# A change to a kernel

A Trainium2 kernel in raw Bass. Each change is traced through the code before it is run; then its result is given, and at the end why.

## The inputs

From the reference program:

~~~python
kernel_name = 'mk_early_fusion_embed_d1_tok_img1024_r4_794f15'
~~~

The reference program's inputs, by name, type and shape:

~~~text
x: float32 [16, 3, 96, 96]
x_txt: int32 [16, 32]
L0_tok_W: float32 [256, 768]
L0_tok_b: float32 [256]
L0_txt_weight_l: float32 [32000, 128]
L0_txt_weight_r: float32 [128, 256]
L0_attn_W_q: float32 [256, 1024]
L0_attn_W_k: float32 [256, 1024]
L0_attn_W_v: float32 [256, 1024]
L0_attn_W_gate: float32 [256, 1024]
L0_attn_b_gate: float32 [1024]
L0_attn_W_o: float32 [1024, 256]
L0_ffn_Wg: float32 [256, 8]
L0_ffn_W1: float32 [8, 256, 512]
L0_ffn_b1: float32 [8, 512]
L0_ffn_W2: float32 [8, 512, 256]
L0_ffn_b2: float32 [8, 256]
~~~

## The kernel

This version passes the check below. Parts that the changes do not touch are left out, as marked.

~~~python
from contextlib import ExitStack
import numpy as np
import concourse.bass as bass
from concourse import mybir
F32 = mybir.dt.float32
F32R = mybir.dt.float32r
I32 = mybir.dt.int32
U32 = mybir.dt.uint32
ALU = mybir.AluOpType
ACT = mybir.ActivationFunctionType
AX_X = mybir.AxisListType.X
P = 128
B, NP, NT = 16, 36, 32
T = NP + NT
TOK = B * T
D, PD = 256, 768
KE = 128
VOCAB = 32000
H, DK = 16, 64
HP = H // 2
E, FH = 8, 512
DC, PC, FC = D // P, PD // P, FH // P
HALF = TOK // 2
GB = 4
G = B // GB
GT = GB * T
HB = B // 2
U_LIMIT = 1e25
LN_EPS = 1e-5
MATS = 3
GATE, KEY, QUERY = range(MATS)
WA = MATS * DC * P
WG = WA + 1 + DC * P
VW = 2 * P
WV = DC * VW
VT = -(-TOK // P)
VC = -(-VT // 2)
VTAIL = TOK - (VT - 1) * P
IT = HP // 2
def score_parts(g):
    end, at, parts = GT * (g + 1), 0, []
# ... lines 42 to 56 left out
BN = -(-TOK // P)
OPB = (0, 1, 2, 3, 5, 4)
OW = D + E
LG = slice(P, P + E)
# ... lines 61 to 65 left out
def build(nc, x_idx, patches, w_tok, b_tok, w_l, w_r, w_attn, w_v, w_o, w_ot, w_gate, w_1, w_2, b_1, b_2, out, xrows, yrows):
    with ExitStack() as ctx:
        def sem(name):
            return ctx.enter_context(nc.semaphore(name))
        cursor = [16512]
        def sb(name, shape, dt=F32, at=None):
            c = cursor if at is None else at
            t = nc.alloc_sbuf_tensor_at(name, shape, dt, offset=c[0])
            c[0] += -(-int(np.prod(shape[1:])) * 4 // 32) * 32
            assert c[0] <= nc.sbuf_usable_end
            return t
        hT = sb("hT", [P, DC, TOK])
        at_xn = cursor[0]
        xnhi = sb("xnhi", [P, DC, TOK], F32R)
        xnlo = sb("xnlo", [P, DC, TOK], F32R)
        start_o = cursor[0]
        oT = sb("oT", [P, HP, TOK])
        wo = sb("wo", [P, HP, OW])
        end_o = cursor[0]
        causal = sb("causal", [P, sum(PW)])
        first = sb("first", [P, HALF])
        ident = sb("ident", [P, P])
        mean_w = sb("mean_w", [P, P])
        ones = sb("ones", [P, 1])
        eps = sb("eps", [P, 1])
        warm = sb("warm", [P, 1])
# ... lines 92 to 97 stand in the diff
        own = sb("own", [P, DC, P + E])
        tri = sb("tri", [P, P], F32R)
        ones_m = sb("ones_m", [P, P], F32R)
        expert_no = sb("expert_no", [P, RT, PICKS, E])
        steps = sb("steps", [P, E, BN])
# ... lines 103 to 115 left out
        before = sb("before", [P, E])
# ... lines 117 to 123 left out
        gath = sb("gath", [P, G, KE])
        gT = sb("gT", [P, B * NT])
        wr = sb("wr", [P, D])
        cursor[0] = max(cursor[0], start_w + E * WF * 4)
        start = cursor[0]
        u_g = sb("u_g", [P, TOK])
        U = sb("U", [P, TOK])
        invU = sb("invU", [P, TOK])
# ... lines 132 to 138 stand in the diff
        pb_end = cursor[0]
        start_hi = (nc.sbuf_usable_end - E * WF * 4) // 32 * 32
        assert pb_end <= start_hi
        w1hi = nc.alloc_sbuf_tensor_at("w1hi", [P, E, WF], F32R, offset=start_hi)
        cursor[0] = start_hi
        wraw = [sb(f"wraw{i}", [P, WA + 1]) for i in range(2)]
        bneg = [sb(f"bneg{i}", [P, 1]) for i in range(2)]
        whi = [sb(f"whi{i}", [P, MATS, DC, P], F32R) for i in range(2)]
        wlo = [sb(f"wlo{i}", [P, MATS, DC, P], F32R) for i in range(2)]
        wv = sb("wv", [P, DC, VW])
        wvhi = sb("wvhi", [P, DC, VW], F32R)
        wvlo = sb("wvlo", [P, DC, VW], F32R)
# ... lines 151 to 190 left out
        xg = [sb(f"xg{i}", [P, D], at=over) for i in range(XG)]
        xthi = [sb(f"xthi{i}", [P, D], F32R, at=over) for i in range(2)]
        xtlo = [sb(f"xtlo{i}", [P, D], F32R, at=over) for i in range(2)]
        hb = [sb(f"hb{i}", [P, FH], at=over) for i in range(2)]
# ... lines 195 to 201 stand in the diff
        gk = [sb(f"gk{i}", [P, TOK], at=over) for i in range(2)]
        gv = [sb(f"gv{i}", [P, TOK], at=over) for i in range(2)]
        head_sum = sb("head_sum", [P, P], at=over)
        gw = sb("gw", [P, WG], at=over)
        gneg = sb("gneg", [P, 1], at=over)
        assert over[0] <= pb_end
        assert cursor[0] <= nc.sbuf_usable_end, cursor[0]
        ps = ctx.enter_context(nc.psum_tensor("ps", [P, 8, 512], F32))
        def slot(k, n=GT):
            return ps[:, 2 * k:2 * k + 2, 0:n]
        def half(t, c, lead=()):
            return t[(slice(None),) + lead + (slice(c * HALF, (c + 1) * HALF),)].rearrange(
# ... lines 214 to 226 stand in the diff
            return ps[:, OPB[r % len(OPB)], LG]
        def token0(r):
            return min(r * P, TOK - P)
        def last_group(r):
            return (token0(r) + P - 1) // GT
        s_idx_in, s_idx, s_gath = sem("s_idx_in"), sem("s_idx"), sem("s_gath")
        s_emb_in = [sem(f"s_emb_in{i}") for i in range(EP + 1)]
        s_wr, s_wo, s_wg = sem("s_wr"), sem("s_wo"), sem("s_wg")
# ... lines 235 to 242 stand in the diff
        s_uok, s_qraw, s_a, s_qa = sem("s_uok"), sem("s_qraw"), sem("s_a"), sem("s_qa")
        s_vmm, s_vev, s_pmm, s_p, s_omm, s_o = (sem(n) for n in ("s_vmm", "s_vev", "s_pmm", "s_p", "s_omm", "s_o"))
        s_wv, s_wvhi, s_wvlo = sem("s_wv"), sem("s_wvhi"), sem("s_wvlo")
        s_okcol, s_okmm, s_ok, s_way = sem("s_okcol"), sem("s_okmm"), sem("s_ok"), sem("s_way")
        s_op, s_mom, s_std2, s_shift, s_norm, s_hrow = (
            sem(n) for n in ("s_op", "s_mom", "s_std2", "s_shift", "s_norm", "s_hrow"))
        s_pick, s_prev, s_count, s_ranked = (sem(n) for n in ("s_pick", "s_prev", "s_count", "s_ranked"))
        s_wot, s_gmean, s_own, s_wogmm, s_wog = (sem(n) for n in ("s_wot", "s_gmean", "s_own", "s_wogmm", "s_wog"))
        s_xrows, s_out = sem("s_xrows"), sem("s_out")
        s_yin, s_comb = [sem(f"s_yin{i}") for i in range(len(COMB))], sem("s_comb")
        s_scat = [sem(f"s_scat{i}") for i in range(NY)]
        s_prob, s_exps, s_share, s_place, s_entry, s_tabmm, s_owner, s_tab = (
            sem(n) for n in ("s_prob", "s_exps", "s_share", "s_place", "s_entry", "s_tabmm", "s_owner", "s_tab"))
        s_w1, s_w2, s_bias, s_w1hi, s_w1lo, s_xthi = (
            sem(n) for n in ("s_w1", "s_w2", "s_bias", "s_w1hi", "s_w1lo", "s_xthi"))
        s_gx = [sem(f"s_gx{i}") for i in range(XG)]
        s_tx, s_xt, s_up, s_hb, s_th, s_hr, s_dn, s_yb = (
            sem(n) for n in ("s_tx", "s_xt", "s_up", "s_hb", "s_th", "s_hr", "s_dn", "s_yb"))
        s_gw, s_gset, s_gproj, s_gread, s_gterm, s_gbc, s_gdone = (
            sem(n) for n in ("s_gw", "s_gset", "s_gproj", "s_gread", "s_gterm", "s_gbc", "s_gdone"))
        s_link, s_link2, s_first, s_causal = sem("s_link"), sem("s_link2"), sem("s_first"), sem("s_causal")
        block = ctx.enter_context(nc.Block())
        def early(n, count):
            return isinstance(n, int) and n < count
# ... lines 267 to 277 left out
        def _(sp):
            sp.dma_start(idx_i[:], x_idx).then_inc(s_idx_in, 16)
            for i in range(EP):
                k = slice(i * PC // EP, (i + 1) * PC // EP)
                sp.dma_start(wtok[:, k], w_tok[:, k]).then_inc(s_emb_in[i], 16)
                sp.dma_start(pt[:, 0, k], patches[0, :, k]).then_inc(s_emb_in[i], 16)
                if i == 0:
                    sp.dma_start(wr[:], w_r).then_inc(s_wr, 16)
# ... lines 286 to 295 stand in the diff
                sp.dma_start(wo[:, :, o:o + P], w_o[:, :, m * P:(m + 1) * P]).then_inc(s_wo, 16)
            sp.dma_start(b1[:], b_1).then_inc(s_bias, 16)
            def load_value_weights(k):
                sp.wait_ge(s_wvlo, k)
                sp.dma_start(wv[:], w_v[k]).then_inc(s_wv, 16)
            load_value_weights(1)
# ... lines 302 to 307 stand in the diff
                    load_value_weights(k + 1)
                for e in (hp - 1,) if hp < HP - 1 else (hp - 1, hp):
                    sp.dma_start(w1[:, e], w_1[:, e]).then_inc(s_w1, 16)
            sp.wait_ge(s_ok, 1)
            in_range = sp.value_load(ok_sum[0:1, 0:1], min_val=0, max_val=P)
            with sp.If(in_range < P):
                with sp.Fori(0, HP) as hp:
                    sp.wait_ge(s_gdone, hp + 1)
                    sp.dma_start(gw[:], w_attn[bass.ds(hp, 1)].rearrange("o p n -> (o p) n")
                                 ).then_inc(s_gw, 16)
            sp.wait_ge(s_way, 1)
            sp.wait_ge(s_o, 4 * HP)
            sp.dma_start(w2[:], w_2).then_inc(s_w2, 16)
            sp.dma_start(b2[:], b_2.to_broadcast([P, E * D])).then_inc(s_bias, 16)
            for r in range(RT):
                sp.wait_ge(s_norm, r + 1)
                p0 = DUP if r == RT - 1 else 0
                for i in range(PICKS):
                    at = i * TOK + token0(r)
                    sp.dma_start(xrows[at + p0:at + P], xrow[p0:P, r]).then_inc(s_xrows, 16)
            sp.wait_ge(s_xrows, 16 * PICKS * RT)
            for i in range(NY):
                sp.wait_ge(s_scat[i], 16 * len(range(i, NB, NY)))
# ... lines 331 to 336 left out
            for n, (r0, r1) in enumerate(COMB):
                sp.wait_ge(s_comb, n + 1)
# ... lines 339 to 341 left out
                else:
                    sp.dma_start(out[r0 * P:TOK], yin[DUP:P, 1, r0]).then_inc(s_out, 16)
            sp.wait_ge(s_out, 16 * len(COMB))
        def three(pe, outs, pairs):
            for n, dst in enumerate(outs):
                for i, (shi, slo, mhi, mlo) in enumerate(pairs):
                    pe.matmul(dst, slo, mhi[n], start=(i == 0), stop=False)
                    pe.matmul(dst, shi, mlo[n], start=False, stop=False)
                    last = pe.matmul(dst, shi, mhi[n], start=False, stop=(i == len(pairs) - 1))
# ... lines 351 to 358 stand in the diff
                        pe.wait_ge(s_emb_in[EP], 16)
# ... lines 360 to 429 stand in the diff
                    first_values(2 + mat)
            def first_values(j):
                if j >= 2:
                    pe.wait_ge(s_vev, j - 1)
                value_tiles(j, 4 + j % 2)
            def value_tiles(j, bank):
                for q in range(2 if j < VC - 1 else 1):
                    r = 2 * j + q
                    w = P if r < VT - 1 else VTAIL
                    tok = slice(r * P, r * P + w)
# ... lines 440 to 445 left out
            def values(k, j):
                pe.wait_ge(s_wvlo, k + 1)
                pe.wait_ge(s_vev, VC * k + j)
                value_tiles(j, 6)
            def pair_scores(a, par, g, bank=4):
                pe.wait_ge(s_qa, 2 * a + 1 + g // 2)
# ... lines 452 to 477 left out
            def pair_step(hp):
                par, chunks = hp % 2, value_chunks(hp)
                def chunk(at):
                    if at in chunks:
                        values(hp // 2 + 1, chunks[at])
                pe.wait_ge(s_wlo, hp + 1)
                if early(hp, 2):
                    pe.wait_ge(s_exp, 2)
                    pe.wait_ge(s_ku, 2)
                pe.wait_ge(s_qraw, 2 * hp - 1)
                project(hp, par, GATE, 0)
                pe.wait_ge(s_qraw, 2 * hp)
                project(hp, par, GATE, 1)
                if early(hp, 2):
                    pe.wait_ge(s_vev, VC)
                else:
                    mix(hp - 2, par, G - 1)
                pair_scores(hp - 1, 1 - par, 0)
                pe.wait_ge(s_exp, 2 * hp + 1)
                project(hp, par, KEY, 0)
                chunk(1)
                pe.wait_ge(s_exp, 2 * hp + 2)
                project(hp, par, KEY, 1)
                mix(hp - 1, 1 - par, 0)
                chunk(2)
                pair_scores(hp - 1, 1 - par, 1)
                pe.wait_ge(s_ku, 2 * hp + 1)
                project(hp, par, QUERY, 0)
                chunk(3)
                mix(hp - 1, 1 - par, 1)
                pair_scores(hp - 1, 1 - par, 2)
                chunk(4)
                pe.wait_ge(s_ku, 2 * hp + 2)
                project(hp, par, QUERY, 1)
# ... lines 512 to 530 stand in the diff
            pe.wait_ge(s_okcol, 1)
            pe.wait_ge(s_vev, VC * IT)
            pe.matmul(ps[0:1, 6, 0:1], ok_col[:, 0:1], ones[:, 0:1], start=True, stop=True).then_inc(s_okmm, 1)
            def out_part(r, a0, a1):
                tok, bank = slice(token0(r), token0(r) + P), OPB[r % len(OPB)]
                if a0 == 0 and r >= len(OPB):
# ... lines 537 to 543 left out
            pe.wait_ge(s_wo, 16 * DC)
            pe.wait_ge(s_qraw, 2 * HP)
# ... lines 546 to 583 left out
            with pe.If(in_range < P):
                for r in range(4):
                    tok = slice(token0(r), token0(r) + P)
# ... lines 587 to 658 left out
            def turn_h(b, par):
                pe.wait_ge(s_hb, b + 1)
                if not early(b, 2):
                    pe.wait_ge(s_hr, b - 1)
                for j in range(FC):
                    last = pe.transpose(ps[:, 3 + par, j * P:(j + 1) * P], hb[par][:, j * P:(j + 1) * P], ident[:])
                last.then_inc(s_th, 1)
# ... lines 666 to 711 left out
        def _(act):
            def embed_patches(c):
                act.wait_ge(s_patch_mm, c + 1)
                for m in range(DC):
                    last = act.activation(
                        hT[:, m, c * HALF:(c + 1) * HALF].rearrange("p (b t) -> p b t", t=T)[:, :, 0:NP],
# ... lines 718 to 732 stand in the diff
                act.wait_ge(s_wload[par], wload)
                if not early(hp, 2):
                    act.wait_ge(s_proj, 2 * MATS * (hp - 1))
                act.activation(whi[par][:].rearrange("p a b n -> p (a b n)"), wraw[par][:, 0:WA], ACT.Copy)
                act.activation(bneg[par][:], wraw[par][:, WA:WA + 1], ACT.Copy, scale=-1.0).then_inc(s_whi, 1)
            def split_values(k):
                act.wait_ge(s_wv, 16 * k + 16)
                if not early(k, 1):
                    act.wait_ge(s_vmm, VC * k)
                act.activation(wvhi[:], wv[:], ACT.Copy).then_inc(s_wvhi, 1)
            def evacuate_gate(hp, par, c):
                tok = slice(c * HALF, (c + 1) * HALF)
                act.wait_ge(s_whi, hp + 1)
                act.wait_ge(s_proj, proj_done(hp, GATE, c))
                if not early(hp, 1):
                    act.wait_ge(s_scan, 2 * hp - 1 + c)
                later = u_g[:, tok].rearrange("p (b t) -> p b t", t=T)[:, :, 1:T]
                act.activation(u_g[:, tok].rearrange("p (j b t) -> p j b t", j=2, t=T)[:, :, :, 1:T],
                               slot(proj_slot(hp, GATE, c)).rearrange("p j (b t) -> p j b t", t=T)[:, :, :, 1:T],
                               ACT.Exp, bias=bneg[par][:], scale=-1.0).then_inc(s_exp, 1)
                act.wait_ge(s_exp, 2 * hp + 1 + c)
                act.activation(later, later, ACT.Copy, bias=1.0).then_inc(s_u, 1)
# ... lines 755 to 759 left out
            def evacuate_values(k, j, bank=6):
                act.wait_ge(s_vmm, VC * k + j + 1)
                if j < VC - 1:
                    act.activation(vt[k % 2][:, 2 * j:2 * j + 2].rearrange("p q d -> p (q d)"), ps[:, bank, :], ACT.Copy
                                   ).then_inc(s_vev, 1)
                else:
                    act.activation(vt[k % 2][0:VTAIL, 2 * j], ps[0:VTAIL, bank, 0:VW], ACT.Copy).then_inc(s_vev, 1)
# ... lines 767 to 770 left out
            def pair_step(hp):
                par, chunks = hp % 2, value_chunks(hp)
                def chunk(at):
                    if at in chunks:
                        evacuate_values(hp // 2 + 1, chunks[at])
                evacuate_gate(hp, par, 0)
                evacuate_gate(hp, par, 1)
                if not early(hp, 2):
                    evacuate_o(hp - 2, G - 1)
                if hp + 1 < HP:
                    split_pair(hp + 1, 1 - par, 16 * ((hp + 1) // 2 + 1))
                chunk(1)
                evacuate_o(hp - 1, 0)
                chunk(2)
                evacuate_q(hp, 0)
                chunk(3)
                evacuate_o(hp - 1, 1)
                chunk(4)
                evacuate_q(hp, 1)
                evacuate_o(hp - 1, 2)
                chunk(5)
            def split_expert(e):
                act.activation(w1hi[:, e], w1[:, e], ACT.Copy).then_inc(s_w1hi, 1)
            act.wait_ge(s_const, 4)
# ... lines 795 to 814 stand in the diff
            evacuate_values(0, 3, 5)
            evacuate_q(0, 1)
            evacuate_values(0, 4, 4)
            for hp in range(1, HP):
                if hp == 1 or (hp % 2 == 0 and hp // 2 + 1 < IT):
                    split_values(hp // 2 + 1)
# ... lines 821 to 846 left out
            def relu(b, par):
# ... lines 848 to 852 left out
                for j in range(FC):
                    col = b1[:, bass.ds(e, 1), j:j + 1].rearrange("p o n -> p (o n)")
                    last = act.activation(hr[par][:, j * P:(j + 1) * P], ps[:, 3 + par, j * P:(j + 1) * P], ACT.Relu,
                                          bias=col)
# ... lines 857 to 861 left out
            def normalise_of(r):
                act.wait_ge(s_shift, r + 1)
                act.activation(xrow[:, r].rearrange("p (c n) -> p c n", n=P), summed(r), ACT.Identity, bias=shift[:, r:r + 1],
                               scale=rstd_r[:, r:r + 1]).then_inc(s_norm, 1)
# ... lines 866 to 888 left out
        def _(dve):
            links = [0]
            def link(ins):
                links[0] += 1
                ins.then_inc(s_link, 1)
                dve.wait_ge(s_link, links[0])
            dve.wait_ge(s_idx_in, 16)
            link(dve.tensor_copy(idx_f[:], idx_i[:]))
            link(dve.tensor_scalar(idx_n[:], idx_f[:], 0.0, float(VOCAB), ALU.is_lt, ALU.mult))
# ... lines 898 to 942 stand in the diff
                if not early(hp, 1):
                    dve.wait_ge(s_a, 4 * hp - 2 + 2 * c)
                dve.tensor_tensor_scan(U[:, c * HALF:(c + 1) * HALF], u_g[:, c * HALF:(c + 1) * HALF], first[:],
                                       1.0, ALU.mult, ALU.add).then_inc(s_scan, 1)
            def decay_keys(hp, par, c):
                dve.wait_ge(s_scan, 2 * hp + c + 1)
                dve.wait_ge(s_proj, proj_done(hp, KEY, c))
                if c == 0 and not early(hp, 2):
                    dve.wait_ge(s_pmm, 4 * hp - 4)
                dve.tensor_tensor(half(kU[par][:, 0:TOK], c), slot(proj_slot(hp, KEY, c)), half(U, c), ALU.mult).then_inc(s_ku, 1)
            def in_bounds(hp):
                dve.wait_ge(s_uok, hp + 1)
                dve.scalar_tensor_tensor(u_ok[:], U[:].rearrange("p (b t) -> p b t", t=T)[:, :, T - 1], U_LIMIT,
                                         u_ok[:], ALU.is_le, ALU.mult).then_inc(s_uok, 1)
            def invert(hp, g):
                if not early(hp, 1):
                    dve.wait_ge(s_qa, 2 * hp - 1 + g // 2)
                dve.reciprocal(invU[:, g * GT:(g + 1) * GT], U[:, g * GT:(g + 1) * GT]).then_inc(s_a, 1)
            def mask(a, g, bank=4):
                dve.wait_ge(s_pmm, 4 * a + g + 1)
# ... lines 963 to 967 left out
            def pair_step(hp, par):
                scan(hp, 0)
                mask(hp - 1, 0)
                scan(hp, 1)
                decay_keys(hp, par, 0)
                decay_keys(hp, par, 1)
                in_bounds(hp)
                invert(hp, 0)
                mask(hp - 1, 1)
                invert(hp, 1)
                mask(hp - 1, 2)
# ... lines 979 to 997 stand in the diff
            for c in range(2):
                scan(0, c)
                decay_keys(0, 0, c)
            in_bounds(0)
            for g in range(G):
# ... lines 1003 to 1012 left out
            def general():
                dve.wait_ge(s_o, 4 * HP)
                dve.wait_ge(s_qa, 2 * HP)
# ... lines 1016 to 1208 left out
        def _(pool):
# ... lines 1210 to 1214 left out
            pool.affine_select(out=ident[:], in_=ident[:], compare_op=ALU.not_equal, fill=1.0, base=0,
                               pattern=[[-1, P]], channel_multiplier=1).then_inc(s_const, 1)
            pool.wait_ge(s_idx, 1)
            for g in range(G):
                pool.indirect_dma_start(out=gath[:, g, :], out_offset=None, in_=w_l,
                                        in_offset=bass.IndirectOffsetOnAxis(ap=idx_u[:, g:g + 1], axis=0),
                                        bounds_check=VOCAB - 1).then_inc(s_gath, 16)
# ... lines 1222 to 1232 left out
            pool.wait_ge(s_causal, 1)
            for g in range(G):
                for r, t0, t1, at in PARTS[g][0:2]:
                    to = PAT[g] + at + t1 - t0
# ... lines 1237 to 1242 stand in the diff
            iota(expert_no[:], [[0, RT], [0, PICKS], [1, E]], 0)
            iota(steps[:], [[0, E], [P, BN]], 0)
            iota(block_start[:], [[P, NB]], 0)
            iota(block_no[:], [[1, NB], [0, E]], 0)
            iota(place[:], [[1, P]], 0)
            iota(row_no[:, 0:RT - 1], [[P, RT - 1], [TOK, PICKS]], 1, 1)
# ... lines 1249 to 1254 left out
            pool.wait_ge(s_link2, 2)
            pool.memset(steps[:, :, 0:1], -1.0)
            pool.memset(row_no[0:DUP, RT - 1], 0.0)
# ... lines 1258 to 1286 stand in the diff
            for hp in range(1, HP):
                if hp % 2 == 0 and hp // 2 + 1 < IT:
                    split_values(hp // 2 + 1)
                pair_step(hp, hp % 2, tail=hp == HP - 1)
            pool.wait_ge(s_w1, 16 * E)
            for e in range(E):
                pool.wait_ge(s_w1hi, e + 1)
                pool.tensor_tensor(w1lo[:, e], w1[:, e], w1hi[:, e].bitcast(F32), ALU.subtract).then_inc(s_w1lo, 1)
            def gather(b):
                if b >= XG:
                    pool.wait_ge(s_tx, b - XG + 1)
                pool.indirect_dma_start(out=xg[b % XG][:], out_offset=None, in_=xrows,
                                        in_offset=bass.IndirectOffsetOnAxis(ap=gather_u[:, b:b + 1], axis=0),
                                        bounds_check=PICKS * TOK - 1).then_inc(s_gx[b % XG], 16)
# ... lines 1301 to 1315 left out
def kernel(x, x_txt, L0_tok_W, L0_tok_b, L0_txt_weight_l, L0_txt_weight_r, L0_attn_W_q, L0_attn_W_k, L0_attn_W_v,
# ... lines 1317 to 1322 left out
    def rows(w, n):
        w = a(w)
        return w.reshape(n, P, w.shape[-1]).transpose(1, 0, 2)
# ... lines 1326 to 1328 left out
    arrays = {
        "x_idx": c(a(x_txt).reshape(G, P).T),
        "patches": c(runs.transpose(0, 3, 2, 1)),
        "w_tok": c(rows(a(L0_tok_W).T, PC)),
        "b_tok": c(a(L0_tok_b).reshape(DC, P).T),
        "w_l": c(a(L0_txt_weight_l)),
        "w_r": c(a(L0_txt_weight_r)),
# ... lines 1336 to 1342 stand in the diff
        "b_1": c(a(L0_ffn_b1).reshape(E, FC, P).transpose(2, 0, 1)),
        "b_2": a(L0_ffn_b2).reshape(1, E * D),
    }
    nc = bacc.Bacc("TRN2", target_bir_lowering=False, num_devices=1)
    ins = {n: nc.dram_tensor(n, v.shape, mybir.dt.from_np(v.dtype), kind="ExternalInput").ap()
# ... lines 1348 to 1354 left out
~~~

## The check

Each version is built for the chip and then run in the instruction-level simulator with its race detector on. The run must end, and the outputs must be finite and agree with the reference within bounds. A version can fail by a data race, a semaphore race, a deadlock, NaN or inf, wrong values, a read of memory that it has not written, or a refusal by the build. The simulator fills memory that was never written with NaN and refuses most reads of bytes that still belong to an earlier tile.

## Change 1, to the kernel above

~~~diff
--- before.py
+++ after.py
@@ -92,6 +92,10 @@
         btok = sb("btok", [P, DC])
         u_ok = sb("u_ok", [P, B])
         ok_col = sb("ok_col", [P, 1])
+        spread1 = [sb(f"spread1{i}", [P, 6]) for i in range(2)]
+        moments1 = sb("moments1", [P, VT, 2])
+        std1 = sb("std1", [P, VT])
+        rstd1 = sb("rstd1", [P, VT])
         ok_sum = sb("ok_sum", [1, 1], I32)
         b1 = sb("b1", [P, E, FC])
         wg = sb("wg", [P, DC, E])
@@ -132,7 +136,6 @@
         qraw = sb("qraw", [P, TOK])
         kU = [sb(f"kU{i}", [P, VT * P]) for i in range(2)]
         ln_end = cursor[0]
-        at_xc = cursor[0]
         qA = [sb(f"qA{i}", [P, TOK]) for i in range(2)]
         vt = [sb(f"vt{i}", [P, VT, VW]) for i in range(2)]
         pb = [sb(f"pb{i}", [P, 2, max(PW)]) for i in range(2)]
@@ -195,7 +198,6 @@
         hr = [sb(f"hr{i}", [P, FH], at=over) for i in range(2)]
         yb = [sb(f"yb{i}", [P, D], at=over) for i in range(NY)]
         assert over[0] <= end_o, (over[0], end_o)
-        xc = nc.alloc_sbuf_tensor_at("xc", [P, 2, DC, HALF], F32, offset=at_xc)
         over = [start]
         gx = sb("gx", [P, DC, TOK], at=over)
         gq, ga, gsum, gprod = (sb(n, [P, TOK], at=over) for n in ("gq", "ga", "gsum", "gprod"))
@@ -214,13 +216,17 @@
                 "p (j n) -> p j n", j=2)
         def banks(t):
             return t.rearrange("p (j n) -> p j n", j=2)
-        def squares(c):
-            return oT[:, DC * c:DC * (c + 1), 0:HALF]
-        def rstd(c):
-            return oT[:, 2 * DC + c, 0:HALF]
-        def deviation_at(c):
-            return oT[:, 2 * DC + 2 + c, 0:HALF]
-        wot = oT[:, 0:4, HALF:HALF + 512]
+        wot = oT[:, 0:DC, 0:HP * P]
+        def stream_tile(i):
+            return oT[:, DC + i, 0:D]
+        def tile_bank(r):
+            return r if r < 4 else 5 + (r - 4) % 3
+        def tile_tokens(r):
+            return P if r < VT - 1 else VTAIL
+        def turned(r):
+            return ps[:, tile_bank(r), D:2 * D].rearrange("p (m t) -> p m t", t=P)[:, :, 0:tile_tokens(r)]
+        def tile_of(t, r):
+            return t[:, :, r * P:r * P + tile_tokens(r)]
         def summed(r):
             return ps[:, OPB[r % len(OPB)], 0:2 * (P + E)].rearrange("p (c n) -> p c n", n=P + E)[:, :, 0:P]
         def gated(r):
@@ -235,8 +241,8 @@
         s_const = sem("s_const")
         s_gt_mm, s_gt = sem("s_gt_mm"), sem("s_gt")
         s_patch_mm, s_text_mm, s_emb, s_txt = sem("s_patch_mm"), sem("s_text_mm"), sem("s_emb"), sem("s_txt")
-        s_mean, s_xc, s_sq, s_var, s_std = sem("s_mean"), sem("s_xc"), sem("s_sq"), sem("s_var"), sem("s_std")
-        s_rstd, s_xn, s_xnhi, s_xnlo = sem("s_rstd"), sem("s_xn"), sem("s_xnhi"), sem("s_xnlo")
+        s_hturn, s_mom1, s_std, s_xn, s_xturn = (sem(n) for n in ("s_hturn", "s_mom1", "s_std", "s_xn", "s_xturn"))
+        s_xnhi, s_xnlo, s_whi0 = sem("s_xnhi"), sem("s_xnlo"), sem("s_whi0")
         s_wload = [sem("s_wload0"), sem("s_wload1")]
         s_whi, s_wlo = sem("s_whi"), sem("s_wlo")
         s_proj, s_exp, s_u, s_scan, s_ku = sem("s_proj"), sem("s_exp"), sem("s_u"), sem("s_scan"), sem("s_ku")
@@ -286,10 +292,9 @@
                     sp.dma_start(btok[:], b_tok).then_inc(s_wr, 16)
                     sp.dma_start(wg[:], w_gate).then_inc(s_wg, 16)
             sp.dma_start(pt[:, 1], patches[1]).then_inc(s_emb_in[EP], 16)
-            for hp in range(2):
-                sp.dma_start(wraw[hp][:], w_attn[hp, :, 0:WA + 1]).then_inc(s_wload[hp], 16)
-                if hp == 0:
-                    sp.dma_start(wv[:], w_v[0]).then_inc(s_wv, 16)
+            sp.dma_start(wraw[0][:], w_attn[0, :, 0:WA + 1]).then_inc(s_wload[0], 16)
+            sp.dma_start(wv[:], w_v[0]).then_inc(s_wv, 16)
+            sp.dma_start(wraw[1][:], w_attn[1, :, 0:WA + 1]).then_inc(s_wload[1], 16)
             sp.dma_start(wot, w_ot).then_inc(s_wot, 16)
             for m in range(DC):
                 o = m * (P + E)
@@ -302,6 +307,7 @@
             for hp in range(1, HP):
                 if hp + 1 < HP:
                     sp.wait_ge(s_wlo, hp)
+                    sp.wait_ge(s_whi, hp)
                     sp.dma_start(wraw[(hp + 1) % 2][:], w_attn[hp + 1, :, 0:WA + 1]).then_inc(s_wload[(hp + 1) % 2], 16)
                 k = hp // 2 + 1
                 if hp % 2 and k + 1 < IT:
@@ -351,8 +357,8 @@
             return last
         @block.tensor
         def _(pe):
-            def embed_patches(c):
-                for k in range(PC):
+            def embed_patches(c, steps):
+                for k in steps:
                     if c == 0 and k % (PC // EP) == 0:
                         pe.wait_ge(s_emb_in[k // (PC // EP)], 32)
                     if c == 1 and k == 0:
@@ -360,70 +366,88 @@
                     for m in range(DC):
                         last = pe.matmul(ps[:, 4 * c + m, 0:HB * NP], wtok[:, k, m * P:(m + 1) * P],
                                          pt[:, c, k, :], start=(k == 0), stop=(k == PC - 1))
-                last.then_inc(s_patch_mm, 1)
+                if k == PC - 1:
+                    last.then_inc(s_patch_mm, 1)
+            def turn_gathered():
+                pe.wait_ge(s_const, 5)
+                pe.wait_ge(s_gath, 16 * G)
+                for g in range(G):
+                    last = pe.transpose(ps[:, 7, g * P:(g + 1) * P], gath[:, g, :], ident[:])
+                last.then_inc(s_gt_mm, 1)
             def embed_text(c):
-                if c == 0:
-                    pe.wait_ge(s_const, 5)
-                    pe.wait_ge(s_gath, 16 * G)
-                    for g in range(G):
-                        last = pe.transpose(ps[:, 7, g * P:(g + 1) * P], gath[:, g, :], ident[:])
-                    last.then_inc(s_gt_mm, 1)
-                    pe.wait_ge(s_gt, 1)
-                    pe.wait_ge(s_wr, 32)
+                pe.wait_ge(s_gt, 1)
+                pe.wait_ge(s_wr, 32)
                 for m in range(DC):
                     last = pe.matmul(ps[:, 4 * c + 2 + m, 0:HB * NT], wr[:, m * P:(m + 1) * P],
                                      gT[:, c * HB * NT:(c + 1) * HB * NT], start=True, stop=True)
                 last.then_inc(s_text_mm, 1)
-            def mean(c):
+            def turn_h(r):
+                c, w = r // 4 if r < 4 else 1, tile_tokens(r)
                 pe.wait_ge(s_emb, c + 1)
                 pe.wait_ge(s_txt, c + 1)
-                for j in range(2):
-                    for m in range(DC):
-                        last = pe.matmul(ps[:, 4 * c + j, 0:GT], mean_w[:], half(hT, c, (m,))[:, j, :],
-                                         start=(m == 0), stop=(m == DC - 1))
-                last.then_inc(s_mean, 1)
-            def variance(c):
-                pe.wait_ge(s_sq, c + 1)
-                for j in range(2):
-                    for m in range(DC):
-                        last = pe.matmul(ps[:, 4 * c + j, 0:GT], mean_w[:], banks(squares(c)[:, m, :])[:, j, :],
-                                         start=(m == 0), stop=(m == DC - 1))
-                last.then_inc(s_var, 1)
+                if r >= 7:
+                    pe.wait_ge(s_xnlo, r - 2)
+                for m in range(DC):
+                    last = pe.transpose(ps[0:w, tile_bank(r), m * P:(m + 1) * P], hT[:, m, r * P:r * P + w], ident[:])
+                last.then_inc(s_hturn, 1)
+            def turn_normed(r):
+                w = tile_tokens(r)
+                pe.wait_ge(s_xn, r + 1)
+                for m in range(DC):
+                    last = pe.transpose(turned(r)[:, m, :], stream_tile(r % 2)[0:w, m * P:(m + 1) * P], ident[0:w, 0:w])
+                last.then_inc(s_xturn, 1)
             def gate_means():
                 pe.wait_ge(s_wg, 16)
-                pe.wait_ge(s_txt, 1)
                 for m in range(DC):
-                    last = pe.matmul(ps[:, 2, 0:E], mean_w[:], wg[:, m, :], start=(m == 0), stop=(m == DC - 1))
+                    last = pe.matmul(ps[:, 6, 0:E], mean_w[:], wg[:, m, :], start=(m == 0), stop=(m == DC - 1))
                 last.then_inc(s_gmean, 1)
-            def gate_of_heads():
-                pe.wait_ge(s_own, 1)
+            def gate_of_heads(a0, a1):
                 pe.wait_ge(s_wot, 16)
-                for a in range(HP):
+                for a in range(a0, a1):
                     for m in range(DC):
-                        last = pe.matmul(ps[:, 2, (1 + a) * E:(2 + a) * E], wot[:, 2 * m + a // 4, a % 4 * P:(a % 4 + 1) * P],
+                        last = pe.matmul(ps[:, 4, a * E:(a + 1) * E], wot[:, m, a * P:(a + 1) * P],
                                          own[:, m, P * (1 - m):P * (1 - m) + E], start=(m == 0), stop=(m == DC - 1))
-                last.then_inc(s_wogmm, 1)
+                if a1 == HP:
+                    last.then_inc(s_wogmm, 1)
             def keep_warm(n, bank):
                 for _ in range(n):
                     pe.matmul(ps[:, bank, :], mean_w[:], first[:, 0:512], start=True, stop=True)
-            def project(hp, par, mat, c):
+            def project(hp, par, mat, c, parts=(0, 1)):
                 k = proj_slot(hp, mat, c)
                 pairs = [(whi[par][:, mat, m, :], wlo[par][:, mat, m, :],
-                          [half(xnhi, c, (m,))[:, j, :] for j in range(2)],
-                          [half(xnlo, c, (m,))[:, j, :] for j in range(2)]) for m in range(DC)]
-                three(pe, [ps[:, 2 * k + j, 0:GT] for j in range(2)], pairs).then_inc(s_proj, 1)
-            def first_projections():
+                          [half(xnhi, c, (m,))[:, j, :] for j in parts],
+                          [half(xnlo, c, (m,))[:, j, :] for j in parts]) for m in range(DC)]
+                last = three(pe, [ps[:, 2 * k + j, 0:GT] for j in parts], pairs)
+                if 1 in parts:
+                    last.then_inc(s_proj, 1)
+            def first_half():
                 pe.wait_ge(s_wlo, 1)
-                pe.wait_ge(s_xnlo, 1)
-                project(0, 0, GATE, 0)
+                turn_h(4)
+                turn_h(5)
+                pe.wait_ge(s_xnlo, 3)
+                project(0, 0, GATE, 0, (0,))
+                turn_h(6)
+                turn_normed(4)
+                pe.wait_ge(s_xnlo, 4)
+                project(0, 0, KEY, 0, (0,))
+                turn_normed(5)
+                turn_h(7)
+                gate_of_heads(0, 4)
+                turn_normed(6)
+                turn_h(8)
+                gate_of_heads(4, HP)
+                turn_normed(7)
+                pe.wait_ge(s_xnlo, 5)
+                project(0, 0, GATE, 0, (1,))
+                turn_normed(8)
+                project(0, 0, KEY, 0, (1,))
                 pe.wait_ge(s_wog, 1)
-                project(0, 0, KEY, 0)
-                project(0, 0, QUERY, 0)
-                pe.wait_ge(s_std, 2)
                 pe.wait_ge(s_wvlo, 1)
                 first_values(0)
+                pe.wait_ge(s_xnlo, VT)
+                project(0, 0, QUERY, 0)
                 first_values(1)
-                pe.wait_ge(s_xnlo, 2)
+            def second_half():
                 for mat, read in ((GATE, s_exp), (KEY, s_ku), (QUERY, s_qraw)):
                     pe.wait_ge(read, 1)
                     project(0, 0, mat, 1)
@@ -512,19 +536,28 @@
                 mix(hp - 1, 1 - par, 2)
                 pair_scores(hp - 1, 1 - par, 3)
                 chunk(5)
-            embed_patches(0)
-            embed_patches(1)
+            embed_patches(0, range(PC))
+            turn_gathered()
+            gate_means()
+            embed_patches(1, (0,))
             embed_text(0)
+            embed_patches(1, (1,))
+            pe.wait_ge(s_own, 1)
             embed_text(1)
-            mean(0)
-            mean(1)
-            gate_means()
-            pe.wait_ge(s_const, 6)
-            variance(0)
-            variance(1)
-            keep_warm(3, 7)
-            gate_of_heads()
-            first_projections()
+            turn_h(0)
+            turn_h(1)
+            embed_patches(1, (2,))
+            turn_h(2)
+            turn_normed(0)
+            embed_patches(1, (3,))
+            turn_h(3)
+            turn_normed(1)
+            embed_patches(1, (4,))
+            turn_normed(2)
+            embed_patches(1, (5,))
+            turn_normed(3)
+            first_half()
+            second_half()
             for hp in range(1, HP):
                 pair_step(hp)
             mix(HP - 2, 0, G - 1)
@@ -718,15 +751,23 @@
                         ps[:, 4 * c + m, 0:HB * NP].rearrange("p (b t) -> p b t", t=NP),
                         ACT.Identity, bias=btok[:, m:m + 1])
                 last.then_inc(s_emb, 1)
-            def square(c):
-                act.wait_ge(s_xc, c + 1)
-                act.activation(squares(c), xc[:, c], ACT.Square).then_inc(s_sq, 1)
-            def deviation(c):
-                act.wait_ge(s_var, c + 1)
-                act.activation(banks(deviation_at(c)), slot(2 * c), ACT.Sqrt, bias=eps[:]).then_inc(s_std, 1)
-            def split_stream(c):
-                act.wait_ge(s_xn, c + 1)
-                act.activation(xnhi[:, :, c * HALF:(c + 1) * HALF], xc[:, c], ACT.Copy).then_inc(s_xnhi, 1)
+            def embed_text(c):
+                act.wait_ge(s_text_mm, c + 1)
+                for m in range(DC):
+                    last = act.activation(
+                        hT[:, m, c * HALF:(c + 1) * HALF].rearrange("p (b t) -> p b t", t=T)[:, :, NP:T],
+                        ps[:, 4 * c + 2 + m, 0:HB * NT].rearrange("p (b t) -> p b t", t=NT), ACT.Copy)
+                last.then_inc(s_txt, 1)
+            def deviation(r):
+                w = tile_tokens(r)
+                act.wait_ge(s_mom1, r + 1)
+                act.activation(std1[0:w, r:r + 1], moments1[0:w, r, 1:2], ACT.Sqrt, bias=eps[0:w]).then_inc(s_std, 1)
+            def split_stream(r):
+                act.wait_ge(s_xturn, r + 1)
+                act.activation(tile_of(xnhi, r), turned(r), ACT.Copy).then_inc(s_xnhi, 1)
+            def keep_gate_of_heads():
+                act.wait_ge(s_wogmm, 1)
+                act.activation(wo[:, :, LG], ps[:, 4, 0:HP * E].rearrange("p (a e) -> p a e", e=E), ACT.Copy).then_inc(s_wog, 1)
             def load_table(func):
                 act.activation(warm[:], eps[:], func)
             def split_pair(hp, par, wload):
@@ -795,20 +836,35 @@
             load_table(ACT.Sqrt)
             act.wait_ge(s_wr, 32)
             embed_patches(0)
-            embed_patches(1)
-            split_pair(0, 0, 16)
-            split_values(0)
-            square(0)
-            square(1)
+            embed_text(0)
+            embed_text(1)
             deviation(0)
             deviation(1)
+            deviation(2)
+            split_stream(0)
+            deviation(3)
+            split_stream(1)
+            split_stream(2)
+            embed_patches(1)
+            split_stream(3)
+            act.wait_ge(s_wload[0], 16)
+            act.activation(bneg[0][:], wraw[0][:, WA:WA + 1], ACT.Copy, scale=-1.0).then_inc(s_whi, 1)
+            deviation(4)
+            deviation(5)
+            split_stream(4)
+            deviation(6)
+            split_stream(5)
+            deviation(7)
+            split_stream(6)
+            deviation(8)
+            split_stream(7)
             load_table(ACT.Exp)
+            split_stream(8)
+            keep_gate_of_heads()
+            evacuate_gate(0, 0, 0)
             split_pair(1, 1, 16)
-            split_stream(0)
-            evacuate_gate(0, 0, 0)
-            split_stream(1)
+            evacuate_values(0, 0, 4)
             evacuate_q(0, 0)
-            evacuate_values(0, 0, 4)
             evacuate_values(0, 1, 5)
             evacuate_gate(0, 0, 1)
             evacuate_values(0, 2, 4)
@@ -898,45 +954,35 @@
             link(dve.tensor_tensor(idx_f[:], idx_f[:], idx_n[:], ALU.add))
             dve.tensor_scalar(idx_u[:], idx_f[:], 0.0, float(VOCAB - 1), ALU.max, ALU.min).then_inc(s_idx, 1)
             dve.memset(u_ok[:], 1.0).then_inc(s_uok, 1)
+            for i in range(2):
+                dve.memset(kU[i][:, TOK:VT * P], 0.0)
+                dve.memset(vt[i][VTAIL:P, VT - 1], 0.0)
             dve.wait_ge(s_gt_mm, 1)
             dve.tensor_copy(gT[:], ps[:, 7, :]).then_inc(s_gt, 1)
-            def embed_text(c):
-                dve.wait_ge(s_text_mm, c + 1)
-                for m in range(DC):
-                    last = dve.tensor_copy(
-                        hT[:, m, c * HALF:(c + 1) * HALF].rearrange("p (b t) -> p b t", t=T)[:, :, NP:T],
-                        ps[:, 4 * c + 2 + m, 0:HB * NT].rearrange("p (b t) -> p b t", t=NT))
-                last.then_inc(s_txt, 1)
-            def centre(c):
-                dve.wait_ge(s_mean, c + 1)
-                dve.wait_ge(s_emb, c + 1)
-                dve.wait_ge(s_txt, c + 1)
-                for m in range(DC):
-                    last = dve.tensor_tensor(banks(xc[:, c, m, :]), half(hT, c, (m,)), slot(2 * c), ALU.subtract)
-                last.then_inc(s_xc, 1)
             def centre_gate():
                 dve.wait_ge(s_gmean, 1)
                 dve.wait_ge(s_const, 5)
                 for m in range(DC):
                     dve.tensor_copy(own[:, m, E * m:E * m + P], ident[:])
-                    last = dve.tensor_tensor(own[:, m, P * (1 - m):P * (1 - m) + E], wg[:, m, :], ps[:, 2, 0:E], ALU.subtract)
+                    last = dve.tensor_tensor(own[:, m, P * (1 - m):P * (1 - m) + E], wg[:, m, :], ps[:, 6, 0:E], ALU.subtract)
                 last.then_inc(s_own, 1)
-            def keep_gate_of_heads():
-                dve.wait_ge(s_wogmm, 1)
-                dve.wait_ge(s_wo, 16 * DC)
-                dve.tensor_copy(wo[:, :, LG], ps[:, 2, E:(1 + HP) * E].rearrange("p (a e) -> p a e", e=E)).then_inc(s_wog, 1)
-            def normalise(c):
-                dve.wait_ge(s_std, c + 1)
-                dve.reciprocal(rstd(c), deviation_at(c)).then_inc(s_rstd, 1)
-                dve.wait_ge(s_rstd, c + 1)
-                dve.wait_ge(s_sq, c + 1)
-                for m in range(DC):
-                    last = dve.tensor_tensor(xc[:, c, m, :], xc[:, c, m, :], rstd(c), ALU.mult)
-                last.then_inc(s_xn, 1)
-            def split_stream(c):
-                dve.wait_ge(s_xnhi, c + 1)
-                tok = slice(c * HALF, (c + 1) * HALF)
-                dve.tensor_tensor(xnlo[:, :, tok], xc[:, c], xnhi[:, :, tok].bitcast(F32), ALU.subtract
+            def take_moments_of(r):
+                w = tile_tokens(r)
+                dve.wait_ge(s_hturn, r + 1)
+                link(dve.bn_stats(spread1[r % 2][0:w], ps[0:w, tile_bank(r), 0:D]))
+                dve.bn_aggr(moments1[0:w, r], spread1[r % 2][0:w]).then_inc(s_mom1, 1)
+            def normalise(r):
+                w = tile_tokens(r)
+                dve.wait_ge(s_std, r + 1)
+                link(dve.reciprocal(rstd1[0:w, r:r + 1], std1[0:w, r:r + 1]))
+                if r >= 2:
+                    dve.wait_ge(s_xturn, r - 1)
+                dve.wait_ge(s_mom1, r + 1)
+                dve.tensor_scalar(stream_tile(r % 2)[0:w], ps[0:w, tile_bank(r), 0:D], moments1[0:w, r, 0:1],
+                                  rstd1[0:w, r:r + 1], ALU.subtract, ALU.mult).then_inc(s_xn, 1)
+            def split_stream(r):
+                dve.wait_ge(s_xnhi, r + 1)
+                dve.tensor_tensor(tile_of(xnlo, r), turned(r), tile_of(xnhi, r).bitcast(F32), ALU.subtract
                                   ).then_inc(s_xnlo, 1)
             def scan(hp, c):
                 dve.wait_ge(s_u, 2 * hp + c + 1)
@@ -979,19 +1025,25 @@
                 invert(hp, 2)
                 invert(hp, 3)
                 mask(hp - 1, 3)
-            embed_text(0)
-            embed_text(1)
-            centre(0)
-            centre(1)
             centre_gate()
-            normalise(0)
-            keep_gate_of_heads()
-            split_stream(0)
-            normalise(1)
-            split_stream(1)
-            for i in range(2):
-                dve.memset(kU[i][:, TOK:VT * P], 0.0)
-                dve.memset(vt[i][VTAIL:P, VT - 1], 0.0)
+            for r in range(4):
+                take_moments_of(r)
+                if r >= 1:
+                    normalise(r - 1)
+                if r >= 2:
+                    split_stream(r - 2)
+            normalise(3)
+            split_stream(2)
+            split_stream(3)
+            for r in range(4, VT):
+                take_moments_of(r)
+                if r >= 5:
+                    normalise(r - 1)
+                if r >= 6:
+                    split_stream(r - 2)
+            normalise(VT - 1)
+            split_stream(VT - 2)
+            split_stream(VT - 1)
             dve.wait_ge(s_const, 6)
             dve.tensor_scalar(causal[:].bitcast(I32), causal[:], -1.0, None, ALU.mult)
             dve.wait_ge(s_first, 1)
@@ -1237,6 +1289,35 @@
                     last = keep_from(causal[:, to - 2 * T:to].rearrange("p (b t) -> p b t", t=T),
                                      [[-T, 2], [0, T]], r * P - (t1 - 2 * T), 1)
             last.then_inc(s_const, 1)
+            def split_pair(hp, par):
+                if not early(hp, 1):
+                    pool.wait_ge(s_whi, hp + 1)
+                pool.tensor_tensor(wlo[par][:].rearrange("p a b n -> p (a b n)"), wraw[par][:, 0:WA],
+                                   whi[par][:].bitcast(F32).rearrange("p a b n -> p (a b n)"), ALU.subtract
+                                   ).then_inc(s_wlo, 1)
+            def scale_q(hp, par):
+                for c in range(2):
+                    pool.wait_ge(s_qraw, 2 * hp + 1 + c)
+                    pool.wait_ge(s_a, 4 * hp + 2 + 2 * c)
+                    if c == 0 and not early(hp, 2):
+                        pool.wait_ge(s_pmm, 4 * hp - 4)
+                    tok = slice(c * HALF, (c + 1) * HALF)
+                    pool.tensor_tensor(qA[par][:, tok], qraw[:, tok], invU[:, tok], ALU.mult).then_inc(s_qa, 1)
+            def pair_step(hp, par, tail=False):
+                if not tail:
+                    split_pair(hp + 1, 1 - par)
+                scale_q(hp, par)
+            def split_values(k):
+                pool.wait_ge(s_wvhi, k + 1)
+                pool.tensor_tensor(wvlo[:], wv[:], wvhi[:].bitcast(F32), ALU.subtract).then_inc(s_wvlo, 1)
+            pool.wait_ge(s_wload[0], 16)
+            pool.tensor_copy(whi[0][:].rearrange("p a b n -> p (a b n)"), wraw[0][:, 0:WA]).then_inc(s_whi0, 1)
+            pool.wait_ge(s_whi0, 1)
+            split_pair(0, 0)
+            pool.memset(u_g[:].rearrange("p (b t) -> p b t", t=T)[:, :, 0:1], 0.0).then_inc(s_first, 1)
+            pool.wait_ge(s_wv, 16)
+            pool.tensor_copy(wvhi[:], wv[:]).then_inc(s_wvhi, 1)
+            split_values(0)
             def iota(t, pattern, base, step=0):
                 return pool.iota(t, pattern=pattern, base=base, channel_multiplier=step,
                                  allow_small_or_imprecise_dtypes=True)
@@ -1258,29 +1339,6 @@
             pool.memset(expert_no[0:DUP, RT - 1], -1.0)
             pool.affine_select(out=tri[:], in_=tri[:], compare_op=ALU.is_gt, fill=0.0, base=0,
                                pattern=[[1, P]], channel_multiplier=-1).then_inc(s_const, 1)
-            def split_pair(hp, par):
-                pool.wait_ge(s_whi, hp + 1)
-                pool.tensor_tensor(wlo[par][:].rearrange("p a b n -> p (a b n)"), wraw[par][:, 0:WA],
-                                   whi[par][:].bitcast(F32).rearrange("p a b n -> p (a b n)"), ALU.subtract
-                                   ).then_inc(s_wlo, 1)
-            def scale_q(hp, par):
-                for c in range(2):
-                    pool.wait_ge(s_qraw, 2 * hp + 1 + c)
-                    pool.wait_ge(s_a, 4 * hp + 2 + 2 * c)
-                    if c == 0 and not early(hp, 2):
-                        pool.wait_ge(s_pmm, 4 * hp - 4)
-                    tok = slice(c * HALF, (c + 1) * HALF)
-                    pool.tensor_tensor(qA[par][:, tok], qraw[:, tok], invU[:, tok], ALU.mult).then_inc(s_qa, 1)
-            def pair_step(hp, par, tail=False):
-                if not tail:
-                    split_pair(hp + 1, 1 - par)
-                scale_q(hp, par)
-            def split_values(k):
-                pool.wait_ge(s_wvhi, k + 1)
-                pool.tensor_tensor(wvlo[:], wv[:], wvhi[:].bitcast(F32), ALU.subtract).then_inc(s_wvlo, 1)
-            split_pair(0, 0)
-            pool.memset(u_g[:].rearrange("p (b t) -> p b t", t=T)[:, :, 0:1], 0.0).then_inc(s_first, 1)
-            split_values(0)
             split_pair(1, 1)
             split_values(1)
             scale_q(0, 0)
@@ -1336,7 +1394,7 @@
         "w_attn": np.concatenate(mats, axis=2),
         "w_v": c(a(L0_attn_W_v).reshape(DC, P, IT, VW).transpose(2, 1, 0, 3)),
         "w_o": c(rows(L0_attn_W_o, HP)),
-        "w_ot": c(rows(a(L0_attn_W_o).T, DC).reshape(P, 4, 512)),
+        "w_ot": c(rows(a(L0_attn_W_o).T, DC)),
         "w_gate": c(rows(L0_ffn_Wg, DC)),
         "w_1": c(a(L0_ffn_W1).reshape(E, DC, P, FH).transpose(2, 0, 1, 3).reshape(P, E, WF)),
         "w_2": c(a(L0_ffn_W2).reshape(E, FC, P, D).transpose(2, 0, 1, 3).reshape(P, E, WF)),
~~~

### Trace

1. Hunks in order.
   - SBUF: adds `spread1`, `moments1`, `std1` and `rstd1` (64+96+64+64 = 288 bytes per partition); drops `xc`.
   - Views: `wot` becomes `oT[:, 0:2, 0:1024]`; `stream_tile(i)` is `oT[:, 2+i, 0:256]`. `tile_bank` gives 0,1,2,3,5,6,7,5,6.
   - Semaphores: new `s_hturn, s_mom1, s_std, s_xn, s_xturn, s_whi0`.
   - sp: adds `wait_ge(s_whi, hp)` before the `wraw` reload.
   - pe: layer norm per 128-token tile by transposes, with the second patch half interleaved; gate means in bank 6, gate of heads in bank 4; projections by part.
   - act: takes text evacuation and `keep_gate_of_heads`; deviation and the hi split go per tile.
   - dve: memsets move early; moments, normalise and the lo split go per tile.
   - pool: splits of pair 0 and values 0 move ahead of the iotas, and pool writes `whi[0]` and `wvhi`.
   - Host: `w_ot` now has shape [128, 2, 1024].

2. Shapes. `rows(W_o.T, DC)` is [128, 2, 1024], equal to `oT[:, 0:2, 0:1024]` (a row holds 1088). The read `wot[:, m, a*P:(a+1)*P]` selects the columns that `2*m + a//4, a%4` selected before. `stream_tile` sits in rows 2 and 3, clear of rows 0 and 1.

3. Does the first bank use collide? Patches half 0 use banks 0,1; half 1 uses 4,5; text uses 2,3 and 6,7. The gathered transpose is in bank 7; text half 1 writes there after `pe.wait_ge(s_gt, 1)`. Gate means lie in bank 6, read by DVE in `centre_gate`; `pe.wait_ge(s_own, 1)` stands before `embed_text(1)`. `turn_h(0)` waits for `s_emb` 1 and `s_txt` 1, so banks 0 to 3 have been evacuated. `turn_h(4)` waits for 2 and 2, so banks 4 to 7 have too.

4. Within a tile's bank, PE writes columns 0:256, DVE reads them, PE writes 256:512, ACT reads, DVE reads. `turn_normed` waits for `s_xn` r+1, after both DVE reads. ACT waits for `s_xturn`, and DVE's lo split for `s_xnhi`. No two engines meet in the bank, which matters because the Trainium skill's PSUM page says even two reads by different engines in one bank and quadrant collide.

5. Bank reuse: tile 7 returns to bank 5 after `s_xnlo` 5, which counts tile 4; tile 8 to bank 6 after `s_xnlo` 6, tile 5. `stream_tile(r % 2)` is rewritten after `s_xturn` r-1, so tile r-2 has been turned.

6. Can the interleaving deadlock? First trips: DVE moments 0 and 1, then `normalise(0)` needs ACT `deviation(0)`, which needs only `s_mom1` 1. At r=2 DVE's `split_stream(0)` needs `s_xnhi` 1; ACT reaches it after `deviation(2)`, whose moments DVE has already issued, and `s_xturn` 1 comes from PE after `turn_h(2)`. At r=3 PE's `turn_h(3)` comes before `turn_normed(1)`; ACT does `deviation(3)`, then `split_stream(1)`. ACT's `embed_patches(1)` needs `s_patch_mm` 2, issued by PE after `turn_normed(2)`, whose `s_xn` 3 is produced at DVE r=3.

7. Later trips: DVE r=6 waits for `s_xnhi` 5. ACT has passed deviations 4 and 5; PE has done `turn_h(6)` and `turn_normed(4)`. `turn_h(7)` then wants `s_xnlo` 5, which is this split. At r=7, `normalise(6)` wants `deviation(6)`, placed after ACT's `split_stream(4)`. `turn_h(8)` wants `s_xnlo` 6, from r=7. At r=8, `normalise(7)` wants `deviation(7)`, after `split_stream(5)`; `normalise(8)` wants `deviation(8)`, after `split_stream(6)`, whose `turn_normed(6)` precedes `turn_h(8)`. Each wait has an earlier producer, so the chain runs out to 9.

8. Are projections fed in time? Part 0 covers tokens 0..271, hence tiles 0 to 2: `s_xnlo` 3. Part 1 covers 272..543, tiles 2 to 4: `s_xnlo` 5. QUERY waits for all nine. `proj_slot` is left out; the printed waits fit GATE in banks 0,1, KEY in 2,3 and QUERY away from the value banks 4,5, and the full `s_xnlo` 9 clears every tile bank for QUERY. Only part 1 increments `s_proj`, in the old order GATE, KEY, QUERY, and matmuls complete in program order per the Trainium skill's TensorE page.

9. Bank 4: `gate_of_heads` follows `s_emb` 2; ACT reads it after `s_wogmm`; `first_values(0)` follows `s_wog`. ACT reaches `keep_gate_of_heads` after `split_stream(8)`, and PE issues `turn_normed(8)` before waiting on `s_wog`. `first_values(1)` in bank 5 comes after `s_xnlo` 9, so tile 7 is finished.

10. The removed `s_wo` wait: ACT writes `wo` columns 128:136, while the DMAs write 0:128 and 136:264. The bytes are disjoint. PE still waits for `s_wo` and `s_wog` before the output part. Interleaved unordered writes already existed in `hT`, patches by ACT and text by DVE.

11. Does the early `s_wlo` 1 release something too soon? sp's reload of `wraw[0]` and the load of `w1` hung on it. ACT's `bneg[0]` still reads `wraw[0]`, so `s_wlo` alone would race; the added `s_whi` 1 comes from that very read. It also follows ACT's `embed_patches(1)` and both text evacuations, so the embedding inputs are spent even if they share bytes with `w1` (those lines are left out).

12. Pool writes `whi[0]`, waits for `s_whi0`, then subtracts; `wvhi` likewise through `s_wvhi` 1. ACT's later `s_wvhi` increment follows `s_vmm` 5, which follows `s_wvlo` 1, so the two increments are ordered. `split_values(1)` waits for 2. SBUF operands suit GpSimd, and it already wrote F32R tiles.

13. Old lifetime of `oT`: attention writes come from ACT's `evacuate_o`, after `s_wogmm` and `s_xturn` 9, so `wot` and the stream tiles are spent. The kU and vt tail memsets moved early; the reason for their late place, `xc` over those bytes, is gone.

14. Numbers: `bn_stats` over 256 columns and `bn_aggr` give mean and population variance; Sqrt with eps, a reciprocal, then (x - mean)*rstd. The last tile has w=64; `ident[0:64, 0:64]`, `eps[0:w]` and `turned` narrow with it. `link` orders `spread1` and `rstd1`, and `s_mom1` orders `moments1`. All rows read were written.

15. Unseen: whether some early buffer overlaps `xnhi` through `at_xn`, now written before patch half 1 ends. The printed `start_w` span of 32 KiB points to embedding inputs sharing with `w1`, not there. The riskiest new access is the reuse of bank 5 by tile 7, closed by `pe.wait_ge(s_xnlo, r - 2)`; next is the `wraw[0]` reload, closed by `sp.wait_ge(s_whi, hp)`. A pass is forecast.

Verdict before the run: it passes the check (chance of passing: 82 in 100).

### Result

The version passed the check. It also gave the right result on a Trainium2 chip.

## Why change 1 passed

A near version failed with a data race:

~~~text
RaceCondition: Single-core race (core 0)
READ(wraw0_113) without proper synchronization with prior op WRITE(wraw0_113) that updates s_wload0 to 32, but this READ only waited on s_wload0 >= 16. The prior op is SDMA packets on HWDGE queue of SP (qSPDynamicHW) engines 0,1,2,3,4,5,6,7,8,9,10,11,12,13,14,15 (#19 on engine 0).
Prior Instruction I-209 :  SP DMACopy wait:S[s_wlo]>=1 out=[dt.float32@wraw0_113_set:[[769, 128], [1, 769]]] in=[dt.float32@w_attn_set+262400:[[1025, 128], [1, 769]]] queue=qSPDynamicHW mode=Copy oob_is_err=True cce_op=AluOpType.bypass single_packet=False ant_dge_precooked=True  update:S[s_wload0]+=16
[cut]
~~~

From that version to this one:

~~~diff
--- before.py
+++ after.py
@@ -308,4 +308,5 @@
                 if hp + 1 < HP:
                     sp.wait_ge(s_wlo, hp)
+                    sp.wait_ge(s_whi, hp)
                     sp.dma_start(wraw[(hp + 1) % 2][:], w_attn[hp + 1, :, 0:WA + 1]).then_inc(s_wload[(hp + 1) % 2], 16)
                 k = hp // 2 + 1
~~~

The likeliest place to break is the reload of `wraw[0]`. Before the change, Pool's `split_pair` always did `pool.wait_ge(s_whi, hp + 1)`. ACT raised `s_whi` on the `bneg` read, its last read of that buffer, so `s_wlo` at 1 told SP that ACT was finished.

Now Pool writes `whi[0]` itself. Its `if not early(hp, 1)` drops that wait for pair 0, so `s_wlo` 1 vouches only for Pool's reads. ACT reads `wraw[0][:, WA:WA + 1]` for `bneg[0]` much later, after `embed_patches(1)` and `split_stream(3)`.

At hp = 1 SP reloads `wraw[0]`. The added `sp.wait_ge(s_whi, hp)` waits for 1, and the first increment of `s_whi` comes from that very `bneg[0]` read.

The near version lacks this line. Its message shows I-209, the SP copy from `w_attn+262400` (pair 2: 2 × 128 × 1025), waiting only on `s_wlo` >= 1 and taking `s_wload0` to 32. A read that waited only for 16 was unordered with it. The reader's id is cut. It is likely ACT's `bneg[0]` read, since Pool's reads precede `s_wlo`.

The rule comes from the message and the code: an overwrite must be ordered after every reader of the old bytes.

The trace in hindsight. The forecast was right. Step 11 decided it: it saw that `s_wlo` alone would race with ACT's `bneg[0]` read and named the added wait on `s_whi`, as the near run confirms. Two details are false, and neither touches the verdict. Step 1 calls `s_std` and `s_xn` new, but the removed lines already declared both. Step 13 says `xc` lay over the `kU` and `vt` tails. `at_xc` was taken after `kU`, and the 8704 bytes of `xc` are exactly the two `qA` tiles, so `xc` does not explain the late place of those memsets.

Step 15 ranked the reuse of bank 5 above the `wraw[0]` reload; the only failing run shown concerns the reload.

Step 8 rested on the left-out `proj_slot`, and steps 11 and 15 on the left-out placement of the embedding inputs. The simulator pass settles for this version that no race was found there. The chip run showed a right result once; it does not prove every ordering.

To carry over. When a split moves part of a buffer's reading to another engine and drops a wait on the way, list every remaining reader of that buffer and check that the next DMA into it waits for a semaphore from each, or for one raised by an engine that had itself waited for that reader.
